# A change to a kernel

A Trainium2 kernel in Tile. Each change is traced through the code before it is run; then its result is given, and at the end why.

## The inputs

From the reference program:

~~~python
kernel_name = 'mk_seq_preln_d2_jaxref_r4_0e266a'
~~~

The reference program's inputs, by name, type and shape:

~~~text
L0_attn_x: float32 [1, 4096, 256]
L0_attn_Wk: float32 [64, 256]
L0_attn_Wv: float32 [64, 256]
L0_attn_Wq: float32 [64, 256]
L0_attn_fast_alpha: float32 []
L0_attn_slow_alpha: float32 []
L0_attn_nm_w1: float32 [128, 64]
L0_attn_nm_b1: float32 [128]
L0_attn_nm_w2: float32 [64, 128]
L0_attn_nm_b2: float32 [64]
L0_attn_ir_w1: float32 [64, 256]
L0_attn_ir_b1: float32 [64]
L0_attn_ir_w2: float32 [1, 64]
L0_attn_ir_b2: float32 [1]
L0_attn_pw: float32 [3, 256]
L0_attn_Wo: float32 [256, 64]
L0_attn_norm_w: float32 [64]
L0_ffn_w_router: float32 [256, 8]
L0_ffn_w1: float32 [8, 256, 1024]
L0_ffn_b1: float32 [8, 1024]
L0_ffn_w2: float32 [8, 1024, 256]
L0_ffn_b2: float32 [8, 256]
L1_attn_time_decay: float32 [256]
L1_attn_time_first: float32 [256]
L1_attn_W_tm: float32 [256, 768]
L1_attn_g1: float32 [256]
L1_attn_b1: float32 [256]
L1_attn_tmk: float32 [1, 1, 256]
L1_attn_tmv: float32 [1, 1, 256]
L1_attn_tmr: float32 [1, 1, 256]
L1_attn_W_cm: float32 [256, 1024]
L1_attn_W_cp: float32 [1024, 256]
L1_attn_g2: float32 [256]
L1_attn_b2: float32 [256]
L1_attn_cmk: float32 [1, 1, 256]
L1_attn_cmr: float32 [1, 1, 256]
L1_ffn_w1_w: float32 [1024, 256]
L1_ffn_w1_s: float32 [1024]
L1_ffn_w2_w: float32 [1024, 256]
L1_ffn_w2_s: float32 [1024]
L1_ffn_h1_w: float32 [1024, 1024]
L1_ffn_h1_s: float32 [1024]
L1_ffn_h2_w: float32 [1024, 1024]
L1_ffn_h2_s: float32 [1024]
L1_ffn_w3_w: float32 [256, 1024]
L1_ffn_w3_s: float32 [256]
~~~

## The kernel

This version passes the check below. Parts that the changes do not touch are left out, as marked.

~~~python
from contextlib import ExitStack
import concourse.bass as bass
import concourse.tile as tile
from concourse import mybir
from concourse.masks import make_identity
from concourse._compat import with_exitstack
F32 = mybir.dt.float32
I32 = mybir.dt.int32
F32R = mybir.dt.float32r
AF = mybir.ActivationFunctionType
ALU = mybir.AluOpType
AX = mybir.AxisListType
P = 128
S = 4096
D = 256
DS = 64
FF = 1024
NE = 8
TB = 512
NB = S // TB
NT = TB // P
PJ = 3 * DS + 3
SL = 256
NSLOT = 2 * S // SL + NE - 1
# ... lines 25 to 28 left out
_COLS = {}
# ... lines 30 to 39 left out
def mk_seq_kernel(ctx: ExitStack, tc: tile.TileContext, a: dict, out: bass.AP):
    nc = tc.nc
    const = ctx.enter_context(tc.tile_pool(name="const", bufs=1))
    ps = ctx.enter_context(tc.tile_pool(name="ps", bufs=1, space=bass.MemoryType.PSUM))
    def psa(shape, name):
        return ps.tile(shape, F32, tag="a", name=name, bufs=3)
    def psb(shape, name):
        return ps.tile(shape, F32, tag="b", name=name, bufs=3)
    def psc(shape, name):
        return ps.tile(shape, F32, tag="c", name=name, bufs=1)
    vec = const.tile([P, NV], F32, name="vec")
    ident = const.tile([P, P], F32, name="ident")
# ... lines 52 to 54 left out
    dram = ctx.enter_context(tc.tile_pool(name="dram", bufs=1, space=bass.MemoryType.DRAM))
    moe_c = ctx.enter_context(tc.tile_pool(name="moe_c", bufs=1))
    ctx_a = ExitStack()
    ac = ctx_a.enter_context(tc.tile_pool(name="ac", bufs=1))
    X = []
# ... lines 60 to 68 left out
    def col(name, i=0, rows=P):
        o, _ = _COLS[name]
# ... lines 71 to 78 left out
    def load_rows(pool, name, w):
        k, n = w.shape
        t = pool.tile([P, k // P, n], F32, name=name)
        nc.sync.dma_start(out=t, in_=w.rearrange("(c p) n -> p c n", p=P))
        return t
    w_pj = ac.tile([P, 2, PJ], F32, name="w_pj")
    for o, nm in ((0, "WkT"), (DS, "WqT"), (2 * DS, "WvT"), (3 * DS, "pwT")):
# ... lines 86 to 90 left out
    for o, nm in ((0, "WvT"), (DS, "ir_w1T")):
# ... lines 92 to 94 left out
    irb = ac.tile([P, 1], F32, name="irb")
    o, _ = _COLS["ir_b1"]
    nc.sync.dma_start(out=irb[DS:], in_=a["vecs"][:DS, o : o + 1])
    w_ir2 = ac.tile([P, 1], F32, name="w_ir2")
    nc.gpsimd.memset(w_ir2, 0.0)
    nc.sync.dma_start(out=w_ir2[DS:], in_=a["ir_w2T"])
    w_nm1 = ac.tile([P, P], F32, name="w_nm1")
    nc.gpsimd.memset(w_nm1, 0.0)
    nc.sync.dma_start(out=w_nm1[:DS], in_=a["nm_w1T"])
    w_nm2 = ac.tile([P, DS], F32, name="w_nm2")
    nc.sync.dma_start(out=w_nm2, in_=a["nm_w2T"])
    one = ac.tile([P, 1], F32, name="one")
    nc.gpsimd.memset(one, 1.0)
    w_o = ac.tile([DS, D], F32, name="w_o")
    nc.sync.dma_start(out=w_o, in_=a["WoT"])
    for b in range(1, NB):
        load_x(b)
    w_rt = load_rows(ac, "w_rt", a["w_router"])
# ... lines 113 to 120 stand in the diff
            for _, _, _, step in sorted(self.steps, key=lambda s: s[:3]):
                step()
    MIX, OUT, FEED, REST = range(4)
    def layernorm(pool, srcs, dst, nm):
        n = len(srcs)
# ... lines 126 to 128 left out
        for i, s in enumerate(srcs):
# ... lines 130 to 132 left out
        nc.scalar.activation(sd, mv[:, :, 1], AF.Sqrt, bias=eps5)
        nc.vector.reciprocal(rs, sd)
        for i, s in enumerate(srcs):
            nc.vector.tensor_scalar(
                dst[:, i, :], s, mv[:, i, 0:1], rs[:, i : i + 1], ALU.subtract, ALU.mult
            )
    def to_features(src, nt, evac, nm):
        for c in range(2):
            pt = psa([P, nt * P], f"{nm}_pt{c}")
            for i in range(nt):
                nc.tensor.transpose(
                    pt[:, i * P : (i + 1) * P], src[:, i, c * P : (c + 1) * P], ident
                )
            evac(c, pt)
# ... lines 147 to 153 stand in the diff
    al = cols("alpha")
    oma = ac.tile([P, 2], F32, name="oma")
    nc.vector.tensor_scalar(oma, al, -1.0, 1.0, ALU.mult, ALU.add)
    ones = ac.tile([P, P + 1], F32, name="ones")
    nc.gpsimd.memset(ones, 1.0)
    cmask = ac.tile([P, 2, P], F32, name="cmask")
    ncmaskT = ac.tile([P, 2, P], F32, name="ncmaskT")
    qdec = ac.tile([P, P], F32, name="qdec")
    kend = ac.tile([P, 2], F32, name="kend")
    ndec = ac.tile([P, 2], F32, name="ndec")
    aend = ac.tile([P, 1], F32, name="aend")
    with tc.tile_pool(name="pow", bufs=1) as tmp:
        shift1 = tmp.tile([P, P + 1], F32, name="shift1")
        nc.gpsimd.affine_select(
            out=shift1, in_=ones, pattern=[[1, P + 1]], compare_op=ALU.is_equal, fill=0.0,
            base=-1, channel_multiplier=-1,
# ... lines 170 to 173 left out
        for f in range(2):
# ... lines 175 to 190 left out
            pd = psa([P, P], f"pd{f}")
            nc.tensor.transpose(pd, pw[:, :P], ident)
            nc.vector.tensor_scalar(ndec[:, f : f + 1], pd[:, 0:1], -1.0, None, ALU.mult)
    before = ac.tile([P, NE, NE], F32, name="before")
    nc.gpsimd.affine_select(
        out=before, in_=ones[:, : NE * NE].rearrange("p (i j) -> p i j", i=NE),
        pattern=[[1, NE], [-1, NE]], compare_op=ALU.is_gt, fill=0.0, base=0,
        channel_multiplier=0,
    )
    mhalf4 = ac.tile([P, NT, 2], F32, name="mhalf4")
    nc.gpsimd.memset(mhalf4, -0.5)
    KQ = []
    for q in range(2):
        t = ac.tile([P, NT, 4, DS], F32, name=f"kq{q}")
        nc.gpsimd.memset(t[:, :, 1, :], 0.0)
        KQ.append(t)
    HS = []
    for q in range(3):
        t = ac.tile([P, P], F32, name=f"h{q}")
        nc.gpsimd.memset(t, 0.0)
        HS.append(t)
    TT = S // P
# ... lines 213 to 225 stand in the diff
    nc.gpsimd.iota(
        ebase, pattern=[[S, NE]], base=0, channel_multiplier=0,
# ... lines 228 to 240 stand in the diff
        base=0, channel_multiplier=-1,
    )
    def send(inst):
        i = inst.ins if hasattr(inst, "ins") else inst
        tc.add_to_no_dep_group("sent", i)
# ... lines 246 to 248 left out
    plan = Plan()
    zs = [{} for _ in range(NB)]
    memory = {"ns": None, "n": 0}
    def moments(b, z, key, i):
        if i == 0:
            z["st"] = a2.tile([P, NT, 6], F32, tag=f"{key}_st", name=f"{key}_st_{b}")
            z["mv"] = a2.tile([P, NT, 2], F32, tag=f"{key}_mv", name=f"{key}_mv_{b}")
        nc.vector.bn_stats(out=z["st"][:, i, :], in_=X[b][:, i, :])
# ... lines 257 to 266 left out
    def flipped(z, c, nm):
        pt = z["pt"] = psb([P, TB], f"{nm}_pt{c}")
# ... lines 269 to 272 left out
    def project(b):
# ... lines 274 to 284 left out
        def flip(c):
            flipped(y, c, f"xnT_{b}")
        def keep(c):
            if c == 0:
                y["xnT"] = a1.tile([P, 2, TB], F32, tag="xnT", name=f"xnT_{b}")
            nc.scalar.copy(y["xnT"][:, c, :], y["pt"])
# ... lines 291 to 319 left out
            y["ph"] = psb([P, TB], f"ph_{b}")
            nc.tensor.matmul(y["ph"], w_nm1, y["vh"], start=True, stop=True)
# ... lines 322 to 339 left out
        def gates():
# ... lines 341 to 345 left out
        def squares():
            y["sq"] = a1.tile([P, NT, 2, DS], F32, tag="sq", name=f"sq_{b}")
# ... lines 348 to 352 left out
            nc.vector.tensor_reduce(rn, y["sq"], AX.X, ALU.add)
# ... lines 354 to 411 left out
        for t, rank, fn in (
            *((-42 + i / 2, REST, lambda i=i: mom(i)) for i in range(NT)), (-40.5, REST, roots),
            *((-38 + i / 2, REST, lambda i=i: norm(i)) for i in range(NT)),
            (-34, MIX, lambda: flip(0)), (-33.5, REST, lambda: keep(0)),
            (-33, MIX, lambda: flip(1)), (-32.5, REST, lambda: keep(1)),
            (-31, MIX, lambda: tokens_(0)), (-30.5, REST, lambda: keep_tokens(0)),
# ... lines 418 to 428 left out
    def factors(b, i):
# ... lines 430 to 432 left out
        def flip():
            y["pk"] = psb([P, 2, P], f"pk_{t_}")
            for g in range(2):
                nc.tensor.transpose(
                    y["pk"][:, g, :], z["KQ"][:, i, 2 * g : 2 * g + 2, :].rearrange("p g d -> p (g d)"),
                    ident,
                )
        def keep():
            y["kq"] = a2.tile([P, 2, P], F32, tag="kqT", name=f"kqT_{t_}")
            nc.scalar.copy(y["kq"], y["pk"])
# ... lines 443 to 460 left out
        def turn(j):
            y["pt"] = psb([P, 2, P], f"pt{j}_{t_}")
            for f in range(2):
                nc.tensor.transpose(y["pt"][:, f, :], y["L"][:, f, 0, :], ident)
# ... lines 465 to 539 left out
        for t, rank, fn in (
            (-13, MIX, flip), (-12.75, OUT, keep), (-12.5, OUT, decayed), (-9, MIX, gram),
            (-8.75, OUT, lower), (-6, MIX, lambda: turn(0)), (-5.75, OUT, lambda: keep_turn(0)),
            (26, MIX, flip_d), (26.25, OUT, keep_d), (31, MIX, write), (31.25, OUT, keep_write),
            (33, MIX, carry), (33.25, OUT, keep_carry), (34, MIX, read),
        ):
# ... lines 546 to 554 left out
    def finish(b):
# ... lines 556 to 586 left out
        def neural():
            ns = z["ns"] = a2.tile([DS, TB], F32, tag="ns", name=f"ns_{b}")
# ... lines 589 to 594 left out
        def reads():
            w2 = a1.tile([P, NT, 2, DS], F32, tag="w2", name=f"w2_{b}")
# ... lines 597 to 610 left out
        def add_neural():
            on = y["on"] = a1.tile([P, NT, DS], F32, tag="on", name=f"on_{b}")
# ... lines 613 to 620 left out
            nc.vector.tensor_reduce(rm, y["on"], AX.X, ALU.add)
# ... lines 622 to 627 left out
            y["po"] = psb([DS, TB], f"po_{b}")
            for i in range(NT):
                nc.tensor.transpose(y["po"][:, i * P : (i + 1) * P], y["o"][:, i, :], ident)
# ... lines 631 to 636 left out
            y["px"] = psb([P, 2, D], f"px_{b}_{g}")
# ... lines 638 to 646 left out
        for t, rank, fn in (
            (56, REST, errors), (56.5, REST, offsets), (57, REST, squares), (57.5, REST, scaled),
            (59.5, REST, surprise), (61.5, REST, spread), (60.5, REST, reads), (61.5, REST, reads2),
            (63, MIX, flip_u), (63.5, REST, updates),
            (65, REST, neural), (68, MIX, flip_n), (68.5, REST, add_neural), (70, REST, squares_o),
            (71, REST, roots_o), (73, REST, norm_o), (75, MIX, flip_o), (75.5, REST, keep_o),
# ... lines 653 to 656 left out
    def route(b):
        y = {}
        bs = slice(b * NT, (b + 1) * NT)
# ... lines 660 to 673 left out
        def flip(c):
            flipped(y, c, f"xr_{b}")
        def keep(c):
            if c == 0:
                y["xT"] = a1.tile([P, 2, TB], F32, tag="xnT", name=f"xrT_{b}")
            nc.scalar.copy(y["xT"][:, c, :], y["pt"])
# ... lines 680 to 707 left out
        def ranks():
# ... lines 709 to 712 left out
            nc.vector.tensor_reduce(y["rk"], gt, AX.X, ALU.add)
        def chosen():
            y["mask"] = a2.tile([P, NT, NE], F32, tag="mask", name=f"mask_{b}")
            nc.vector.tensor_scalar(y["mask"], y["rk"], 1.5, None, ALU.is_lt)
            for q in range(2):
                nc.vector.tensor_scalar(sel[:, q, bs, :], y["rk"], float(q), None, ALU.is_equal)
        def counts():
            y["pc"] = psb([P, 2, NT, NE], f"pc_{b}")
            for q, w in ((0, earlier), (1, ones[:, :P])):
# ... lines 722 to 725 left out
        def places():
            pc = y["pc"]
            pos = a2.tile([P, NT, NE], F32, tag="pos", name=f"pos_{b}")
            for i in range(NT):
                nc.vector.tensor_tensor(pos[:, i, :], pc[:, 0, i, :], run, ALU.add)
                nc.vector.tensor_tensor(run, pc[:, 1, i, :], run, ALU.add)
            sp = a2.tile([P, 2, NT, NE], F32, tag="sp", name=f"sp_{b}")
            nc.vector.tensor_tensor(
                sp, sel[:, :, bs, :], bcast(pos.unsqueeze(1), [P, 2, NT, NE]), ALU.mult
# ... lines 735 to 740 stand in the diff
                send(
                    nc.gpsimd.indirect_dma_start(
                        out=xe_d,
                        out_offset=bass.IndirectOffsetOnAxis(ap=placei[:, q, t : t + 1], axis=0),
                        in_=y["xn"][:, i, :], in_offset=None,
                    )
                )
        def gates():
            sg = a2.tile([P, 2, NT, NE], F32, tag="sp", name=f"sg_{b}")
            nc.vector.tensor_tensor(
                sg, sel[:, :, bs, :], bcast(y["pr"].unsqueeze(1), [P, 2, NT, NE]), ALU.mult
            )
            nc.vector.tensor_reduce(gate[:, :, bs], sg, AX.X, ALU.add)
        for t, rank, fn in (
            *((i / 2, REST, lambda i=i: mom(i)) for i in range(NT)), (1.5, REST, roots),
            *((3.5 + i / 2, REST, lambda i=i: norm(i)) for i in range(NT)),
            (6, MIX, lambda: flip(0)), (6.5, REST, lambda: keep(0)),
            (7, MIX, lambda: flip(1)), (7.5, REST, lambda: keep(1)),
# ... lines 759 to 765 stand in the diff
        project(b)
        for i in range(NT):
            factors(b, i)
        finish(b)
        route(b)
    on = mybir.EngineType
# ... lines 772 to 887 stand in the diff
    )
    CH = 1024
    flag = moe_c.tile([P, 1], F32, name="flag")
    flagi = moe_c.tile([1, 1], I32, name="flagi")
    FFP = [(nm, src, j, CH // n, n) for nm, src, k, n in FFW for j in range(0, k, CH // n)]
# ... lines 893 to 928 stand in the diff
    mhalf = moe_c.tile([P, 2, NI], F32, name="mhalf")
    nc.gpsimd.memset(mhalf, -0.5)
    def root_of(rs, var):
        nc.vector.tensor_scalar(rs, var, LN_EPS, None, ALU.add)
# ... lines 933 to 935 left out
    def tokens(d, n):
        return d[n * TC : (n + 1) * TC, :].rearrange("(i p) d -> p i d", p=P)
    TURN = 22
    WHEN = dict(
        load=2, gathers=(-2, -1, 0, 1), combine=12, moments=13, roots=13, norm_a=14, norm_i=14,
        flip_a=16, keep_a=16, flip_i=17, keep_i=17, project=(19, 26, 34), share=(18, 25, 33),
        mix=(20, 27, 35),
        maxima=26, steps=27, decays=28, sums=29, logs=30, differences=31, sides=32, weights=34,
        gates=37, values=36, state=37, total=38, invert=(41, 42, 43, 43), divide=44, gated=45,
        result=46,
        flip_back=48, moments_c=50, roots_c=50, norm_c=51.5, shares=53, flip_c=54, keep_c=54,
# ... lines 947 to 953 stand in the diff
        at = plan.at
        omt = cc.tile([P, 6], F32, name="omt")
        nc.vector.tensor_scalar(omt, cols("tm"), -1.0, 1.0, ALU.mult, ALU.add)
        omk = cc.tile([P, 2], F32, name="omk")
# ... lines 958 to 961 left out
        for nm, start in (("m", NEG_INF), ("s", 0.0), ("bb", NEG_INF), ("aa", 0.0)):
            carry[nm] = cc.tile([P, 2, 1], F32, name=f"carry_{nm}")
            nc.gpsimd.memset(carry[nm], start)
        zs = [{} for _ in range(NC)]
        def stats(srcs, nm, part):
# ... lines 967 to 969 left out
            for i, x in enumerate(srcs):
# ... lines 971 to 980 left out
        def flipped(src, nm):
            pt = psb([P, 2, TC], nm)
            for c in range(2):
                for i in range(NI):
                    nc.tensor.transpose(
                        pt[:, c, i * P : (i + 1) * P], src[:, i, c * P : (c + 1) * P], ident
                    )
            return pt
        def fetch(n):
            z = zs[n]
            def load():
                if n == 0:
                    z["x"] = cc.tile([P, NI, D], F32, name="xt_0")
                else:
                    z["x"] = c2.tile([P, NI, D], F32, tag="x", name=f"xt_{n}", bufs=5)
                nc.sync.dma_start(out=z["x"], in_=tokens(x1_d, n))
            def gather(q, i):
                if q == 0 and i == 0:
                    z["yg"] = c1.tile([P, 2, NI, D], F32, tag="yg", name=f"yg_{n}")
# ... lines 1000 to 1006 stand in the diff
            for q in range(2):
                for i in range(NI):
                    at(base + WHEN["gathers"][2 * q + i], REST, lambda q=q, i=i: gather(q, i))
        def time_mix(n):
            z = zs[n]
            base = TURN * n
# ... lines 1013 to 1045 left out
            def keep_i():
                xiT = z["xiT"] = c2.tile([P, 2, TC], F32, tag="fT", name=f"xiT_{n}")
                for c in range(2):
                    nc.scalar.activation(
                        xiT[:, c, :], z["pi"][:, c, :], AF.Identity, scale=col("g1", c),
                        bias=col("b1", c),
# ... lines 1052 to 1084 left out
        def wkv(n):
            z = zs[n]
            base = TURN * n
# ... lines 1088 to 1094 left out
            def keep(nm, y):
                nc.vector.tensor_copy(carry[nm], y[:, :, -1:])
# ... lines 1097 to 1104 left out
            def steps():
# ... lines 1106 to 1149 left out
            def gates():
# ... lines 1151 to 1196 left out
        def channel_mix(n, turn):
            z = zs[n]
            base = TURN * turn
# ... lines 1200 to 1218 left out
            def flip():
                z["pc"] = flipped(z["xn"], f"xcT_{n}")
            def keep():
                xnT = z["xnT"] = c2.tile([P, 2, TC], F32, tag="fT", name=f"xcT_{n}")
                for c in range(2):
                    nc.scalar.activation(
                        xnT[:, c, :], z["pc"][:, c, :], AF.Identity, scale=col("g2", c),
                        bias=col("b2", c),
                    )
            def shares():
                z["xk"] = c1.tile([P, 2, TC], F32, tag="xk", name=f"xk_{n}")
# ... lines 1230 to 1236 left out
            def up(g, h):
                pk = z["pk", g, h] = psb([P, 2, TC], f"pcm_{n}_{g}_{h}")
                for u in range(2):
                    j = 4 * g + 2 * u + h
                    for c in range(2):
                        nc.tensor.matmul(
                            pk[:, u, :], w_cm[:, c, j * P : (j + 1) * P], z["xnT"][:, c, :],
                            start=(c == 0), stop=(c == 1),
                        )
# ... lines 1246 to 1262 left out
            def down(c, half):
                if c == 0 and half == 0:
                    z["pv"] = psc([P, 2, TC], f"pcp_{n}")
                for q in range(NF // 2):
                    g, h, u = half, q // 2, q % 2
                    j = 4 * g + 2 * u + h
                    nc.tensor.matmul(
                        z["pv"][:, c, :], w_cp[:, j, c * P : (c + 1) * P], z["k2"][:, g, h, u, :],
                        start=(half == 0 and q == 0), stop=(half == 1 and q == NF // 2 - 1),
                    )
# ... lines 1273 to 1279 left out
            def flip_out():
                z["py"] = psb([P, NI, D], f"py_{n}")
                for i in range(NI):
                    for c in range(2):
                        nc.tensor.transpose(
                            z["py"][:, i, c * P : (c + 1) * P], z["y"][:, c, i * P : (i + 1) * P],
                            ident,
# ... lines 1287 to 1289 left out
            for rank, name, step in (
                (MIX, "flip_back", flip_back), (REST, "moments_c", moments), (REST, "roots_c", roots),
                (REST, "norm_c", norm), (MIX, "flip_c", flip), (REST, "keep_c", keep),
                (REST, "shares", shares), (REST, "share_r", share_r), (OUT, "gate_r", gate_r),
                (REST, "gated_c", gated), (REST, "total_c", total), (MIX, "flip_out", flip_out),
                (REST, "result_c", result),
            ):
                at(base + WHEN[name], rank, step)
            for (g, h), t in zip(((0, 0), (0, 1), (1, 0), (1, 1)), WHEN["up"]):
                at(base + t, MIX, lambda g=g, h=h: up(g, h))
                for q, step in ((1, mix), (2, relu), (2, square)):
# ... lines 1301 to 1327 stand in the diff
            ]
        def product(pp, w, x, k, kk):
            for u in range(2):
                nc.tensor.matmul(
                    pp, w, x[u][:, k, :], start=(k == 0 and u == 0), stop=(k == kk - 1 and u == 1)
                )
        def split(out, jj, h, copy):
            copy(out[0][:, jj, :], h)
            nc.vector.tensor_tensor(out[1][:, jj, :], h, out[0][:, jj, :].bitcast(F32), ALU.subtract)
        def chunk(n, x, base):
            z = {"part": {}}
            def moments():
                st = d2.tile([P, NI, 6], F32, tag="st", name=f"ln5_st_{n}", bufs=1)
                mv = z["mv"] = d2.tile([P, NI, 2], F32, tag="mv", name=f"ln5_mv_{n}", bufs=1)
# ... lines 1342 to 1344 left out
            def roots():
                z["rs"] = d2.tile([P, NI], F32, tag="rs", name=f"ln5_rs_{n}", bufs=1)
# ... lines 1347 to 1354 left out
            def flip():
                z["pt"] = psf([P, 2, TC], f"xfT_{n}")
                for c in range(2):
                    for i in range(NI):
                        nc.tensor.transpose(
                            z["pt"][:, c, i * P : (i + 1) * P],
                            z["xn"][:, i, c * P : (c + 1) * P], ident,
                        )
            def keep():
                xT = z["x"] = halves("x", [P, 2, TC], f"xf_{n}", 1)
                nc.scalar.copy(xT[0], z["pt"])
                nc.vector.tensor_tensor(xT[1], z["pt"], xT[0].bitcast(F32), ALU.subtract)
            def fetch(q):
                w = d2.tile([P, FF], F32R, tag="part", name=f"part_{n}_{q}", bufs=4)
                if q < NF:
                    src = a["h2T"][:, q * P : (q + 1) * P]
                else:
                    src = a["w3T"][(q - NF) * FF // 2 : (q - NF + 1) * FF // 2, :]
                v = z["part"][q] = w.rearrange("p (c n) -> p c n", n=src.shape[1])
                nc.gpsimd.dma_start(out=v, in_=src.rearrange("(c p) n -> p c n", p=P))
# ... lines 1375 to 1425 left out
            def store():
                nc.vector.tensor_tensor(z["ot"], z["ot"], x(), ALU.add)
                nc.sync.dma_start(out=tokens(out, n), in_=z["ot"])
# ... lines 1429 to 1447 left out
    def ff_whole(own):
        d1 = own.enter_context(tc.tile_pool(name="d1", bufs=1))
        d2 = own.enter_context(tc.tile_pool(name="d2", bufs=2))
# ... lines 1451 to 1457 left out
        for b in range(NB):
# ... lines 1459 to 1477 left out
            for nm, src in (("sh1", "h1T"), ("sh2", "h2T")):
                nxt = d2.tile([P, NF, TB], F32, tag="h", name=f"g{nm}_{b}")
                for j in range(NF):
                    w = part(src, NF, j, P, b)
                    pp = psa([P, TB], f"pg{nm}_{b}_{j}")
                    for k in range(NF):
                        nc.tensor.matmul(
                            pp, w[:, k, :], cur[:, k, :], start=(k == 0), stop=(k == NF - 1)
# ... lines 1486 to 1488 left out
            ot = d1.tile([P, NT, D], F32, tag="ot", name=f"og_{b}")
            for i in range(NT):
                pp = psb([P, D], f"pg3_{b}_{i}")
                for k in range(NF):
                    nc.tensor.matmul(
                        pp, cur[:, k, i * P : (i + 1) * P], w3s[:, k, :],
                        start=(k == 0), stop=(k == NF - 1),
                    )
                nc.vector.tensor_tensor(ot[:, i, :], pp, cols("s3"), ALU.mult)
                nc.gpsimd.tensor_tensor(ot[:, i, :], ot[:, i, :], xb[:, i, :], ALU.add)
# ... lines 1499 to 1526 stand in the diff
    import concourse.tile as _tile
    from concourse import mybir as _mybir
    from concourse.bass_utils import run_bass_kernel_spmd as _run
    g = {k: _np.asarray(v) for k, v in inputs.items()}
    def chunks(v):
        return v.reshape(-1, P).T
# ... lines 1533 to 1537 left out
    parts = {
        "alpha": _np.concatenate([spread(g[A0 + "fast_alpha"]), spread(g[A0 + "slow_alpha"])], axis=1),
        "ir_b1": padded(g[A0 + "ir_b1"]),
        "ir_b2": spread(g[A0 + "ir_b2"]),
        "nm_b1": chunks(g[A0 + "nm_b1"]),
        "nm_b2": padded(g[A0 + "nm_b2"]),
        "norm_w": padded(g[A0 + "norm_w"]),
        "b1e": chunks(g[M0 + "b1"]),
        "wd": chunks(g[A1 + "time_decay"]),
        "wu": chunks(g[A1 + "time_first"]),
# ... lines 1548 to 1599 left out
~~~

## The check

Each version is built for the chip and then run in the instruction-level simulator with its race detector on. The run must end, and the outputs must be finite and agree with the reference within bounds. A version can fail by a data race, a semaphore race, a deadlock, NaN or inf, wrong values, a read of memory that it has not written, or a refusal by the build. The simulator fills memory that was never written with NaN and refuses most reads of bytes that still belong to an earlier tile. Tile gives a tile its slot at its first write; tiles of one tag take their slots in the order in which the code first writes them, while other ready work may be reordered; a deadlock over slots is found when the kernel is built. The race detector takes semaphore waits and drains, with what follows from them, as order. Queue order serves between TensorE's matmuls and transposes, except in the row-tile case below; on another engine it does not order a compute instruction's write after an earlier compute instruction's read, whatever the distance. It also counts as data races, when nothing orders them, two engines on one PSUM bank and 32-partition quadrant, reads included; two matmuls from different row tiles of one tiling mode into one bank and quadrant; and two Pool instructions in which different Q7 cores both read or both write the same 16 partitions, the cores being counted from each operand's start partition. A wait on an engine's compute instruction covers its earlier compute instructions. Most reads of SBUF or PSUM bytes last written under another tensor's name are refused, padding included.

## Change 1, to the kernel above

~~~diff
--- before.py
+++ after.py
@@ -113,8 +113,8 @@
     def bcast(ap, shape):
         return ap.to_broadcast(shape)
     class Plan:
-        def __init__(self):
-            self.steps = []
+        def __init__(self, steps=()):
+            self.steps = list(steps)
         def at(self, time, rank, step):
             self.steps.append((time, rank, len(self.steps), step))
         def run(self):
@@ -147,7 +147,7 @@
     x1_d = dram.tile([S, D], F32, name="x1_d")
     x2_d = dram.tile([S, D], F32, name="x2_d")
     xe_d = dram.tile([NE * S, D], F32, name="xe_d")
-    ys_d = dram.tile([NSLOT * SL, D], F32, name="ys_d")
+    ys_d = dram.tile([NE * S, D], F32, name="ys_d")
     NF = FF // P
     a1 = ctx_a.enter_context(tc.tile_pool(name="a1", bufs=1))
     a2 = ctx_a.enter_context(tc.tile_pool(name="a2", bufs=2))
@@ -213,13 +213,14 @@
     sel = ac.tile([P, 2, TT, NE], F32, name="sel")
     gate = moe_c.tile([P, 2, TT], F32, name="gate")
     place = ac.tile([P, 2, TT], F32, name="place")
-    placei = ac.tile([P, 2, TT], I32, name="placei")
+    placei = moe_c.tile([P, 2, TT], I32, name="placei")
     run = ac.tile([P, NE], F32, name="run")
     zero = ac.tile([P, D], F32, name="zero")
     nc.gpsimd.memset(zero, 0.0)
-    for r in range(NE * S // (8 * P)):
+    for r in range(2 * NE * S // (8 * P)):
+        d, r = (xe_d, ys_d)[r * 8 * P // (NE * S)], r % (NE * S // (8 * P))
         nc.sync.dma_start(
-            out=xe_d[r * 8 * P : (r + 1) * 8 * P, :].rearrange("(p r) d -> p r d", r=8),
+            out=d[r * 8 * P : (r + 1) * 8 * P, :].rearrange("(p r) d -> p r d", r=8),
             in_=bcast(zero.unsqueeze(1), [P, 8, D]),
         )
     ebase = ac.tile([P, NE], F32, name="ebase")
@@ -228,13 +229,15 @@
         allow_small_or_imprecise_dtypes=True,
     )
     nc.gpsimd.tensor_copy(run, ebase)
-    step = ac.tile([P, S // SL], F32, name="step")
     sid = ac.tile([P, NSLOT], F32, name="sid")
-    eid = ac.tile([P, NE], F32, name="eid")
-    for t, pat in ((step, [[SL, S // SL]]), (sid, [[1, NSLOT]]), (eid, [[1, NE]])):
-        nc.gpsimd.iota(
-            t, pattern=pat, base=0, channel_multiplier=0, allow_small_or_imprecise_dtypes=True
-        )
+    nc.gpsimd.iota(
+        sid, pattern=[[1, NSLOT]], base=0, channel_multiplier=0, allow_small_or_imprecise_dtypes=True
+    )
+    slots = ac.tile([P, NSLOT], F32, name="slots")
+    nc.gpsimd.memset(slots, 0.0)
+    begun = ac.tile([P, 1], F32, name="begun")
+    nc.gpsimd.memset(begun, 0.0)
+    started = {"n": begun}
     earlier = ac.tile([P, P], F32, name="earlier")
     nc.gpsimd.affine_select(
         out=earlier, in_=ones[:, :P], pattern=[[1, P]], compare_op=ALU.is_gt, fill=0.0,
@@ -735,6 +738,45 @@
             )
             nc.vector.tensor_reduce(place[:, :, bs], sp, AX.X, ALU.add)
             nc.vector.tensor_copy(placei[:, :, bs], place[:, :, bs])
+        def firsts():
+            y["sc"] = a2.tile([P, 2, NT], F32, tag="sc", name=f"sc_{b}")
+            nc.vector.tensor_scalar(y["sc"], place[:, :, bs], 1.0 / SL, None, ALU.mult)
+            si = a2.tile([P, 2, NT], I32, tag="si", name=f"si_{b}")
+            nc.vector.tensor_copy(si, y["sc"])
+            y["sf"] = a2.tile([P, 2, NT], F32, tag="sf", name=f"sf_{b}")
+            nc.vector.tensor_copy(y["sf"], si)
+            nc.vector.tensor_tensor(y["sf"], y["sf"], y["sc"], ALU.is_equal)
+        def count_firsts():
+            y["pf"] = psb([P, 2, 2 * NT], f"pfs_{b}")
+            for q, w in ((0, earlier), (1, ones[:, :P])):
+                nc.tensor.matmul(
+                    y["pf"][:, q, :], w, y["sf"].rearrange("p q i -> p (q i)"), start=True, stop=True
+                )
+        def numbers():
+            pf = y["pf"]
+            after = a2.tile([P, 2 * NT], F32, tag="after", name=f"after_{b}")
+            nc.vector.tensor_tensor_scan(
+                after, ones[:, : 2 * NT], pf[:, 1, :], started["n"], ALU.mult, ALU.add
+            )
+            started["n"] = after[:, 2 * NT - 1 :]
+            y["nr"] = a2.tile([P, 2 * NT], F32, tag="nr", name=f"nr_{b}")
+            nc.vector.tensor_tensor(y["nr"], pf[:, 0, :], after, ALU.add)
+            nc.vector.tensor_tensor(y["nr"], y["nr"], pf[:, 1, :], ALU.subtract)
+            nc.vector.tensor_tensor(y["sf"], y["sf"], place[:, :, bs], ALU.mult)
+        def entries():
+            sn = [P, NSLOT, 2 * NT]
+            y["en"] = a1.tile(sn, F32, tag="en", name=f"en_{b}")
+            nc.vector.tensor_tensor(
+                y["en"], bcast(y["nr"].unsqueeze(1), sn), bcast(sid.unsqueeze(2), sn), ALU.is_equal
+            )
+            nc.vector.tensor_tensor(
+                y["en"], y["en"],
+                bcast(y["sf"].rearrange("p q i -> p (q i)").unsqueeze(1), sn), ALU.mult,
+            )
+        def table():
+            es = a2.tile([P, NSLOT], F32, tag="es", name=f"es_{b}")
+            nc.vector.tensor_reduce(es, y["en"], AX.X, ALU.add)
+            nc.vector.tensor_tensor(slots, slots, es, ALU.add)
         def sends(q):
             for i in range(NT):
                 t = b * NT + i
@@ -759,7 +801,8 @@
             (9, MIX, logits), (9.5, REST, below), (12, REST, exps), (14, REST, probs),
             (15, REST, equal), (16, REST, ranks), (17, REST, chosen), (19, MIX, counts),
             (19.5, REST, places), (20.5, REST, lambda: sends(0)), (21.5, REST, lambda: sends(1)),
-            (22, REST, gates),
+            (20.5, REST, firsts), (22, MIX, count_firsts), (22.5, REST, numbers), (23.5, REST, entries),
+            (24.5, REST, table), (25, REST, gates),
         ):
             plan.at(4 * PACE * b + (ROUTE if b < NB - 1 else LAST) + t, rank, fn)
     for b in range(NB):
@@ -772,116 +815,29 @@
     with tc.manual_schedule(engines={on.PE, on.Activation, on.DVE, on.SP}):
         plan.run()
     NS2 = SL // P
-    first_e = ac.tile([P, NE], F32, name="first_e")
-    expi = moe_c.tile([P, NSLOT], I32, name="expi")
-    yi = moe_c.tile([P, 2, TT], I32, name="yi")
-    offi = moe_c.tile([P, NSLOT], I32, name="offi")
+    expi = moe_c.tile([1, NSLOT], I32, name="expi")
+    offi = moe_c.tile([1, NSLOT], I32, name="offi")
     with tc.tile_pool(name="tab", bufs=1) as tab:
-        n_of = tab.tile([P, NE], F32, name="n_of")
-        nc.vector.tensor_tensor(n_of, run, ebase, ALU.subtract)
-        m1 = tab.tile([P, NE, S // SL], F32, name="m1")
+        po = psb([1, NSLOT], "po_t")
+        nc.tensor.matmul(po, ones[:, 0:1], slots, start=True, stop=True)
+        off = tab.tile([1, NSLOT], F32, name="off")
+        nc.vector.tensor_copy(off, po)
+        nc.vector.tensor_copy(offi, off)
+        sn = [1, NSLOT, NE]
+        ge = tab.tile(sn, F32, name="ge")
         nc.vector.tensor_tensor(
-            m1, bcast(n_of.unsqueeze(2), [P, NE, S // SL]),
-            bcast(step.unsqueeze(1), [P, NE, S // SL]), ALU.is_gt,
+            ge, bcast(off.unsqueeze(2), sn), bcast(ebase[0:1].unsqueeze(1), sn), ALU.is_ge
         )
-        ns = tab.tile([P, NE], F32, name="n_slots")
-        nc.vector.tensor_reduce(ns, m1, AX.X, ALU.add)
-        m2 = tab.tile([P, NE, NE], F32, name="m2")
-        nc.vector.tensor_tensor(m2, before, bcast(ns.unsqueeze(1), [P, NE, NE]), ALU.mult)
-        nc.vector.tensor_reduce(first_e, m2, AX.X, ALU.add)
-        end = tab.tile([P, NE], F32, name="end")
-        nc.vector.tensor_tensor(end, first_e, ns, ALU.add)
-        m3 = tab.tile([P, NSLOT, NE], F32, name="m3")
-        nc.vector.tensor_tensor(
-            m3, bcast(sid.unsqueeze(2), [P, NSLOT, NE]),
-            bcast(end.unsqueeze(1), [P, NSLOT, NE]), ALU.is_ge,
-        )
-        es = tab.tile([P, NSLOT], F32, name="es")
-        nc.vector.tensor_reduce(es, m3, AX.X, ALU.add)
-        nc.vector.tensor_scalar(es, es, NE - 1.0, None, ALU.min)
-        nc.vector.tensor_copy(expi, es)
-        base = tab.tile([P, NE], F32, name="base")
-        nc.vector.scalar_tensor_tensor(base, first_e, -float(SL), ebase, ALU.mult, ALU.add)
-        nc.vector.tensor_tensor(
-            m3, bcast(es.unsqueeze(2), [P, NSLOT, NE]), bcast(eid.unsqueeze(1), [P, NSLOT, NE]),
-            ALU.is_equal,
-        )
-        nc.vector.tensor_tensor(m3, m3, bcast(base.unsqueeze(1), [P, NSLOT, NE]), ALU.mult)
-        off = tab.tile([P, NSLOT], F32, name="off")
-        nc.vector.tensor_reduce(off, m3, AX.X, ALU.add)
-        nc.vector.scalar_tensor_tensor(off, sid, float(SL), off, ALU.mult, ALU.add)
-        nc.vector.tensor_scalar(off, off, float(NE * S - SL), None, ALU.min)
-        nc.vector.tensor_copy(offi, off)
-        to = tab.tile([P, NE], F32, name="to")
-        nc.vector.scalar_tensor_tensor(to, first_e, float(SL), ebase, ALU.mult, ALU.subtract)
-        for q in range(2):
-            sq_ = tab.tile([P, TT, NE], F32, tag="sq", name=f"sq_y{q}")
-            nc.vector.tensor_tensor(sq_, sel[:, q], bcast(to.unsqueeze(1), [P, TT, NE]), ALU.mult)
-            sr = tab.tile([P, TT], F32, tag="sr", name=f"sr_y{q}")
-            nc.vector.tensor_reduce(sr, sq_, AX.X, ALU.add)
-            nc.vector.tensor_tensor(sr, sr, place[:, q], ALU.add)
-            nc.vector.tensor_copy(yi[:, q], sr)
+        es = tab.tile([1, NSLOT], F32, name="es")
+        nc.vector.tensor_reduce(es, ge, AX.X, ALU.add)
+        nc.vector.tensor_scalar(expi, es, -1.0, None, ALU.add)
     ctx_a.close()
     ctx_r = ExitStack()
     rw = ctx_r.enter_context(tc.tile_pool(name="rw", bufs=1))
     moe_stack = ExitStack()
-    mw = moe_stack.enter_context(tc.tile_pool(name="mw", bufs=3))
-    mt = moe_stack.enter_context(tc.tile_pool(name="mt", bufs=2))
+    mw = moe_stack.enter_context(tc.tile_pool(name="mw", bufs=2, side="right"))
+    mt = moe_stack.enter_context(tc.tile_pool(name="mt", bufs=2, side="right"))
     OB1 = _COLS["b1e"][0]
-    def slot_up(s):
-        e = nc.values_load(expi[0:1, s : s + 1], engines=[on.SP], min_val=0, max_val=NE - 1)
-        row = nc.values_load(
-            offi[0:1, s : s + 1], engines=[on.Pool], min_val=0, max_val=NE * S - SL
-        )
-        xg = mt.tile([P, NS2, D], F32, tag="xg", name=f"xg_{s}", bufs=3)
-        nc.gpsimd.dma_start(
-            out=xg, in_=xe_d[bass.ds(row, SL), :].rearrange("(i p) d -> p i d", p=P)
-        )
-        w1 = mw.tile([P, 2, FF], F32, tag="w1", name=f"w1_{s}")
-        nc.sync.dma_start(
-            out=w1, in_=a["w1"][bass.ds(e, 1)].rearrange("e (c p) h -> p (e c) h", p=P)
-        )
-        b1 = mw.tile([P, NF], F32, tag="b1", name=f"b1_{s}")
-        nc.sync.dma_start(out=b1, in_=a["vecs"][:, bass.ds(e * NF + OB1, NF)])
-        w2 = mw.tile([P, NF, D], F32, tag="w2", name=f"w2_{s}")
-        nc.sync.dma_start(
-            out=w2, in_=a["w2"][bass.ds(e, 1)].rearrange("e (c p) n -> p (e c) n", p=P)
-        )
-        b2 = mw.tile([P, D], F32, tag="b2", name=f"b2_{s}")
-        nc.sync.dma_start(out=b2, in_=a["b2"][bass.ds(e, 1), :].to_broadcast([P, D]))
-        pt = psa([P, 2, SL], f"pxg_{s}")
-        for c in range(2):
-            for i in range(NS2):
-                nc.tensor.transpose(
-                    pt[:, c, i * P : (i + 1) * P], xg[:, i, c * P : (c + 1) * P], ident
-                )
-        xT = mt.tile([P, 2, SL], F32, tag="xT", name=f"xgT_{s}")
-        nc.vector.tensor_copy(xT, pt)
-        hT = mt.tile([P, NF, SL], F32, tag="hT", name=f"hT_{s}")
-        for h in range(NF):
-            ph = psa([P, SL], f"peh_{s}_{h}")
-            for c in range(2):
-                nc.tensor.matmul(
-                    ph, w1[:, c, h * P : (h + 1) * P], xT[:, c, :],
-                    start=(c == 0), stop=(c == 1),
-                )
-            nc.scalar.activation(
-                hT[:, h, :], ph, AF.Gelu_apprx_tanh, bias=b1[:, h : h + 1]
-            )
-        return w2, b2, hT
-    def slot_down(s, w2, b2, hT):
-        y = mt.tile([P, NS2, D], F32, tag="y", name=f"y_{s}")
-        for i in range(NS2):
-            px = psb([P, D], f"peo_{s}_{i}")
-            for h in range(NF):
-                nc.tensor.matmul(
-                    px, hT[:, h, i * P : (i + 1) * P], w2[:, h, :],
-                    start=(h == 0), stop=(h == NF - 1),
-                )
-            nc.vector.tensor_tensor(y[:, i, :], px, b2, ALU.add)
-        nc.sync.dma_start(
-            out=ys_d[s * SL : (s + 1) * SL, :].rearrange("(i p) d -> p i d", p=P), in_=y
-        )
     FFW = (
         ("w1r", "w1T", 2, FF), ("w2r", "w2T", 2, FF), ("h1r", "h1T", NF, FF), ("h2r", "h2T", NF, FF),
         ("w3r", "w3T", NF, D),
@@ -893,36 +849,130 @@
     odd = mt.tile([P, len(FFP)], F32, name="odd", bufs=1)
     def ff_check(q):
         nm, src, j, kc, n = FFP[q]
-        t = mt.tile([P, kc, n], F32, tag="fft", name=f"fft_{q}")
+        t = mt.tile([P, kc, n], F32, tag="fft", name=f"fft_{q}", bufs=1)
         nc.sync.dma_start(
             out=t, in_=a[src][j * P : (j + kc) * P, :].rearrange("(c p) n -> p c n", p=P)
         )
-        r = mt.tile([P, kc, n], F32R, tag="ffr", name=f"ffr_{q}")
+        r = mt.tile([P, kc, n], F32R, tag="ffr", name=f"ffr_{q}", bufs=1)
         nc.gpsimd.tensor_copy(r, t)
         nc.gpsimd.tensor_tensor(t, t, r.bitcast(F32), ALU.subtract)
         ne = t.rearrange("p c n -> p (c n)")
         nc.scalar.activation(ne, ne, AF.Abs, accum_out=odd[:, q : q + 1])
-    held = None
-    for s in range(NSLOT):
-        now = slot_up(s)
-        if s == 2:
-            w_tm = load_rows(rw, "w_tm", a["W_tm"])
-            w_cm = load_rows(rw, "w_cm", a["W_cm"])
-            w_cp = load_rows(rw, "w_cp", a["W_cp"])
-        if held is not None:
-            slot_down(s - 1, *held)
-        held = now
-        if 0 < s <= len(FFP):
-            ff_check(s - 1)
-        if s == len(FFP) + 1:
-            nc.vector.tensor_scalar(odd, odd, 0.0, None, ALU.not_equal)
-            nc.vector.tensor_reduce(flag, odd, AX.X, ALU.max)
-            pfl = psc([1, P], "pfl")
-            nc.tensor.transpose(pfl, flag, ident)
-            nc.vector.tensor_reduce(flag[0:1, :], pfl, AX.X, ALU.max)
-            nc.vector.tensor_copy(flagi, flag[0:1, :])
-    slot_down(NSLOT - 1, *held)
-    moe_stack.close()
+    def ff_flag():
+        nc.vector.tensor_scalar(odd, odd, 0.0, None, ALU.not_equal)
+        nc.vector.tensor_reduce(flag, odd, AX.X, ALU.max)
+        pfl = psc([1, P], "pfl")
+        nc.tensor.transpose(pfl, flag, ident)
+        nc.vector.tensor_reduce(flag[0:1, :], pfl, AX.X, ALU.max)
+        nc.vector.tensor_copy(flagi, flag[0:1, :])
+    w_tm = rw.tile([P, 2, 3 * D], F32, name="w_tm")
+    w_cm = rw.tile([P, 2, FF], F32, name="w_cm")
+    w_cp = rw.tile([P, NF, D], F32, name="w_cp")
+    SLOT = 2 * NF
+    CUT = 103
+    AMONG = ((0, 0.0), (6, 24.3), (7, 25.5), (8, 28.5), (12, 40.5), (22, 5.0 * SLOT))
+    def among(t):
+        turn, t = t // TURN, t % TURN
+        for (t0, at0), (t1, at1) in zip(AMONG, AMONG[1:]):
+            if t0 <= t < t1:
+                return 16 * SLOT + 5 * SLOT * turn + at0 + (at1 - at0) * (t - t0) / (t1 - t0)
+    def experts():
+        plan = Plan()
+        zs = [{} for _ in range(NSLOT)]
+        def slot(s):
+            z = zs[s]
+            def fetch():
+                e = nc.values_load(expi[0:1, s : s + 1], engines=[on.SP], min_val=0, max_val=NE - 1)
+                z["row"] = nc.values_load(
+                    offi[0:1, s : s + 1], engines=[on.Pool], min_val=0, max_val=NE * S - SL
+                )
+                z["xg"] = mt.tile([P, NS2, D], F32, tag="xg", name=f"xg_{s}", bufs=3)
+                nc.gpsimd.dma_start(
+                    out=z["xg"],
+                    in_=xe_d[bass.ds(z["row"], SL), :].rearrange("(i p) d -> p i d", p=P),
+                )
+                z["w1"] = mw.tile([P, 2, FF], F32, tag="w1", name=f"w1_{s}")
+                nc.sync.dma_start(
+                    out=z["w1"], in_=a["w1"][bass.ds(e, 1)].rearrange("e (c p) h -> p (e c) h", p=P)
+                )
+                z["b1"] = mw.tile([P, NF], F32, tag="b1", name=f"b1_{s}", bufs=3)
+                nc.sync.dma_start(out=z["b1"], in_=a["vecs"][:, bass.ds(e * NF + OB1, NF)])
+                z["e"] = e
+                z["b2"] = mw.tile([P, D], F32, tag="b2", name=f"b2_{s}", bufs=3)
+                nc.sync.dma_start(out=z["b2"], in_=a["b2"][bass.ds(e, 1), :].to_broadcast([P, D]))
+            def fetch2():
+                z["w2"] = mw.tile([P, NF, D], F32, tag="w2", name=f"w2_{s}")
+                nc.sync.dma_start(
+                    out=z["w2"],
+                    in_=a["w2"][bass.ds(z["e"], 1)].rearrange("e (c p) n -> p (e c) n", p=P),
+                )
+            def flip():
+                z["pt"] = psa([P, 2, SL], f"pxg_{s}")
+                for c in range(2):
+                    for i in range(NS2):
+                        nc.tensor.transpose(
+                            z["pt"][:, c, i * P : (i + 1) * P], z["xg"][:, i, c * P : (c + 1) * P],
+                            ident,
+                        )
+            def keep():
+                z["xT"] = mt.tile([P, 2, SL], F32, tag="xT", name=f"xgT_{s}")
+                nc.vector.tensor_copy(z["xT"], z["pt"])
+            def up(h):
+                z["ph", h] = psa([P, SL], f"peh_{s}_{h}")
+                for c in range(2):
+                    nc.tensor.matmul(
+                        z["ph", h], z["w1"][:, c, h * P : (h + 1) * P], z["xT"][:, c, :],
+                        start=(c == 0), stop=(c == 1),
+                    )
+            def gelu(h):
+                if h == 0:
+                    z["hT"] = mt.tile([P, NF, SL], F32, tag="hT", name=f"hT_{s}")
+                nc.scalar.activation(
+                    z["hT"][:, h, :], z["ph", h], AF.Gelu_apprx_tanh, bias=z["b1"][:, h : h + 1]
+                )
+            def down(i, k):
+                if k == 0:
+                    z["px"] = psa([P, D], f"peo_{s}_{i}")
+                for h in (2 * k, 2 * k + 1):
+                    nc.tensor.matmul(
+                        z["px"], z["hT"][:, h, i * P : (i + 1) * P], z["w2"][:, h, :],
+                        start=(h == 0), stop=(h == NF - 1),
+                    )
+            def add(i):
+                if i == 0:
+                    z["y"] = mt.tile([P, NS2, D], F32, tag="y", name=f"y_{s}")
+                nc.vector.tensor_tensor(z["y"][:, i, :], z["px"], z["b2"], ALU.add)
+            def store():
+                nc.gpsimd.dma_start(
+                    out=ys_d[bass.ds(z["row"], SL), :].rearrange("(i p) d -> p i d", p=P), in_=z["y"]
+                )
+            base = SLOT * s
+            plan.at(base - SLOT - NF + 0.5 if s > 1 else s - 20, REST, fetch)
+            plan.at(base - 0.1 if s > 1 else s - 20, REST, fetch2)
+            plan.at(base - NF + 0.5, MIX, flip)
+            plan.at(base - NF + 1, OUT, keep)
+            for h in range(NF):
+                plan.at(base + h, FEED, lambda h=h: up(h))
+                plan.at(base + h + 1, OUT, lambda h=h: gelu(h))
+            base += SLOT + (NF if s < NSLOT - 1 else 0)
+            for i in range(NS2):
+                for k in range(NF // 2):
+                    plan.at(base + 4 * i + k, FEED, lambda i=i, k=k: down(i, k))
+                plan.at(base + 4 * i + 4, OUT, lambda i=i: add(i))
+            plan.at(base + NF, REST, store)
+        for s in range(NSLOT):
+            slot(s)
+        for k, (w, nm) in enumerate(((w_tm, "W_tm"), (w_cm, "W_cm"), (w_cp, "W_cp"))):
+            plan.at(
+                k, REST,
+                lambda w=w, nm=nm: nc.sync.dma_start(
+                    out=w, in_=a[nm].rearrange("(c p) n -> p c n", p=P)
+                ),
+            )
+        for q in range(len(FFP)):
+            plan.at(SLOT / 2 * (q + 2), REST, lambda q=q: ff_check(q))
+        plan.at(SLOT / 2 * (len(FFP) + 4), REST, ff_flag)
+        return plan
     TC = 256
     NC = S // TC
     NI = TC // P
@@ -947,7 +997,7 @@
         up=(57, 58, 60, 61), share_r=60, gate_r=61, down=(66, 67, 68, 69), gated_c=69, total_c=71,
         flip_out=73, result_c=74, done=81,
     )
-    def mixing(own, plan, done):
+    def mixing(own, plan):
         cc = own.enter_context(tc.tile_pool(name="cc", bufs=1))
         c1 = own.enter_context(tc.tile_pool(name="c1", bufs=1))
         c2 = own.enter_context(tc.tile_pool(name="c2", bufs=2))
@@ -1000,7 +1050,7 @@
                 t = n * NI + i
                 nc.gpsimd.indirect_dma_start(
                     out=z["yg"][:, q, i, :], out_offset=None, in_=ys_d,
-                    in_offset=bass.IndirectOffsetOnAxis(ap=yi[:, q, t : t + 1], axis=0),
+                    in_offset=bass.IndirectOffsetOnAxis(ap=placei[:, q, t : t + 1], axis=0),
                 )
             base = TURN * n
             at(base + WHEN["load"], REST, load)
@@ -1301,27 +1351,26 @@
                     at(base + t + q, REST, lambda step=step, g=g, h=h: step(g, h))
             for (c, half), t in zip(((0, 0), (0, 1), (1, 0), (1, 1)), WHEN["down"]):
                 at(base + t, MIX, lambda c=c, half=half: down(c, half))
+        chunks = []
         for n in range(NC):
             fetch(n)
             time_mix(n)
             wkv(n)
             channel_mix(n, n or NC)
-            done(n, lambda z=zs[n]: z["x"], TURN * (n or NC) + WHEN["done"])
+            chunks.append((n, lambda z=zs[n]: z["x"], TURN * (n or NC) + WHEN["done"]))
+        return chunks
     def ff_split(own, plan):
-        fw = own.enter_context(tc.tile_pool(name="fw", bufs=1))
         d2 = own.enter_context(tc.tile_pool(name="d2", bufs=2))
         at = plan.at
-        r = {nm: fw.tile([P, k, n], F32R, name=nm) for nm, _, k, n in FFW[:3]}
+        r = dict(ff_in)
         banks = [0]
         def psf(shape, name):
             banks[0] += 1
             if banks[0] % 4:
                 return psa(shape, name)
             return ps.tile(shape, F32, tag="p", name=name, bufs=1)
-        def load(nm, src):
-            nc.gpsimd.dma_start(out=r[nm], in_=a[src].rearrange("(c p) n -> p c n", p=P))
-        for t, w in ((30, "w1"), (34, "w2"), (52, "h1")):
-            at(t, REST, lambda w=w: load(f"{w}r", f"{w}T"))
+        r["h1r"] = d2.tile([P, NF, FF], F32R, name="h1r", bufs=1)
+        nc.gpsimd.dma_start(out=r["h1r"], in_=a["h1T"].rearrange("(c p) n -> p c n", p=P))
         def halves(tag, shape, nm, bufs=None):
             return [
                 d2.tile(shape, F32R, tag=f"{tag}{u}", name=f"{nm}_{u}", bufs=bufs) for u in ("hi", "lo")
@@ -1499,28 +1548,37 @@
             nc.sync.dma_start(
                 out=out[b * TB : (b + 1) * TB, :].rearrange("(i p) d -> p i d", p=P), in_=ot
             )
+    front = Plan()
+    chunks = mixing(ctx_r, front)
+    ff_in = {nm: rw.tile([P, k, n], F32R, name=nm) for nm, _, k, n in FFW[:2]}
+    for t, (nm, src, _, _) in zip((30, 34), FFW):
+        front.at(
+            t, REST,
+            lambda nm=nm, src=src: nc.gpsimd.dma_start(
+                out=ff_in[nm], in_=a[src].rearrange("(c p) n -> p c n", p=P)
+            ),
+        )
+    front.steps.sort(key=lambda s: s[:3])
+    later = [s for s in front.steps if s[0] >= CUT]
+    both = experts()
+    for t, rank, _, step in front.steps[: len(front.steps) - len(later)]:
+        both.at(among(t), rank, step)
+    with tc.manual_schedule():
+        both.run()
+    moe_stack.close()
+    with ExitStack() as own:
+        plan = Plan(later)
+        chunk = ff_split(own, plan)
+        for n, x, time in chunks:
+            plan.at(time, REST, lambda n=n, x=x: nc.sync.dma_start(out=tokens(x2_d, n), in_=x()))
+            chunk(n, x, time)
+        with tc.manual_schedule():
+            plan.run()
+    ctx_r.close()
     inexact = nc.values_load(flagi, min_val=0, max_val=1)
-    with tc.If(inexact == 1) as exact:
-        with ExitStack() as own:
-            plan = Plan()
-            chunk = ff_split(own, plan)
-            mixing(own, plan, chunk)
-            with tc.manual_schedule():
-                plan.run()
-    with exact.Else():
-        with ExitStack() as own:
-            plan = Plan()
-            mixing(
-                own, plan,
-                lambda n, x, time: plan.at(
-                    time, REST, lambda: nc.sync.dma_start(out=tokens(x2_d, n), in_=x())
-                ),
-            )
-            with tc.manual_schedule():
-                plan.run()
+    with tc.If(inexact > 0):
         with ExitStack() as own:
             ff_whole(own)
-    ctx_r.close()
 def kernel(**inputs):
     import numpy as _np
     import concourse.bacc as _bacc
~~~

### Trace

1. Hunks in order:
- `Plan.__init__` takes steps.
- `ys_d` grows to `[NE * S, D]` and is zeroed with `xe_d`. `placei` moves to `moe_c`.
- `step`, `eid` go; `slots`, `begun`, `started` come.
- `firsts`, `count_firsts`, `numbers`, `entries`, `table` join `route` (pools a1/a2, PSUM tag b).
- `po`, `off`, `ge` give `[1, NSLOT]` `offi`, `expi`.
- `mw`, `mt` go right; `fft`, `ffr` get one buffer.
- `experts()` plans slots through PSUM tag a. `mixing` returns chunks; its gathers use `placei`.
- `ff_split` takes `ff_in`; `h1r` moves to d2. The tail splits steps at CUT = 103 and runs `ff_whole` under `inexact > 0`.

2. Zero fill. Trips run 0..63. r=0 picks index 0, r=31 gives 31744//32768 = 0, r=32 gives 1 with inner r=0, r=63 gives inner 31. The right-hand tuple uses the old r. All 32768 rows of both tensors are written, so a gather over `in_=ys_d` finds no unwritten row.

3. Do `firsts` find slot starts? `place` is at most 32767 and 1/256 is exact. After a cast to int and back, equality holds only for multiples of 256 under either rounding. `counts` uses `mask` over both choices, so each place belongs to one (token, q).

4. `numbers`. `after` is state*1 + pf[:,1,:], an inclusive count. `nr` = earlier in column + inclusive - column total, an exclusive rank. The first start gets 0, and the next block begins at `after[:, 7:]`. Is that `after` overwritten? a2 has two buffers; block b writes the other slot and b+1 waits for the release of b-1, whose readers ended in block b. `begun` is memset to 0. Each DVE instruction has at most one PSUM tensor input, which is legal; the Trainium skill's PSUM page forbids two.

5. `count_firsts` makes two matmuls with start in one bank. The second clears written bits, not data, and the first is a finished single-matmul group. The eight columns per q are disjoint.

6. `entries` and `table`. A non-first token has sf=0. Each partition adds its place at its rank, and `slots` sums eight blocks. `po` adds 128 partitions with one nonzero at most, so it is exact. Starts number at most 8192/256 + 7 = 39 = NSLOT. Unused entries give off=0, expert 0: the same rows recomputed with the same values. For off=4096 the `ge` count is 2, minus 1 is expert 1; for 32512 it is 7. Both registers stay in bounds. `slots` is memset, and `sid` and `ebase` are written before use.

7. `placei` holds e*S + position; stores go to `ys_d[bass.ds(row, SL)]` in that layout, so the gather rows match. The tile outlives `ctx_a` in `moe_c`.

8. Does a gather come before its slot's store? Tile orders only accesses already in program order. Chunk 0's first gather is at t=-2: turn -1, t=20, at 256 - 80 + 72.1 = 248.1. A store for slot s stands at 16s+32, so s=0..13 precede. Block 0 starts at most 4+7 = 11 slots. Chunk 2: 408.1, slots up to 23, needed 15. Chunk 4: 568.1, slots up to 33, needed 19. From chunk 5, t=108 is past CUT and all slots are done. The early reads are covered for any routing.

9. Store against gather on `ys_d`: both are Pool DMAs on one DRAM tile. The Trainium skill's DMA page states that one queue does not order such a pair; the tracked dependency puts a semaphore wait between them. The `sent` no-dependency group wraps only sends into `xe_d`.

10. Buffers in `experts`. `w1` (2): fetch(s) at 16s-23.5, last read of s-2 at 16s-25. `w2` (2): 16s-0.1 against 16s-1. `hT` (2): 16s+1 against 16s-1. `y`: s-2 is stored at 16s before its add at 16s+28. `b2` (3): fetch(s) at 16s-23.5, but `add(1)` of s-3 reads at 16s-16. Is this a deadlock? SP stops at `b2_3` (24.5) until `add(1)` of slot 0 at 32. That add needs `w2_0`, issued at -20, `hT_0` and PE downs at 24..31. The flip of slot 2 between them needs `xg_2`, issued at 8.5. The ff_check at 24 precedes the blocked DMA and the one at 32 follows the add by rank. `w2_2` at 31.9 is first read at 56. No instruction before the add needs SP's later ones, so SP stalls and resumes. Mixing's x load at 264.1 is read only at combine, 296.5. The last slot: `b2_38` at 584.5, `b2_35` freed at 592, used at 628; no cycle.

11. PSUM tag a, three banks. Each step evacuates `ph` at h+1 OUT before the next FEED. In the down phase `px` and `pt` are live together. `add(0)` at +4 OUT precedes `down(1,0)` FEED, so `z["px"]` is the old tile. The last slot's downs at 624 follow slot 37's, ended at 624 OUT. Any tag a uses of mixing's own would fall in left-out lines and cannot be counted; printed mixing steps use b and c. `pfl` on c is at 208, before mixing begins.

12. `among` rises within a turn and meets 80 at t=22, so front order is kept. t=102 gives about 624. `Plan(later)` keeps old indices while new ones start at len(later). Ties may interleave chunk and mixing steps, but each chunk's own indices still rise. The earliest chunk time is 22+81 = 103, so no chunk step is needed before CUT, and all `x()` values exist when called.

13. Lifetimes. `w_tm`, `w_cm`, `w_cp` load at 0, 1, 2 before 248. `ff_in` lives in `rw` and is loaded at t=30, 34. `h1r` takes its own DMA in d2 after the moe pools close. Expert space: mw 16384+16384+96+3072 = 35936, mt 6144+4096+16384+4096+4096+4096 plus `odd` is about 39000. It shares time with mixing, as ff_split's larger pool does; the full total needs left-out tiles.

14. Tail. `ff_split` writes `out`, and `x2_d` is stored for every chunk. If the weights are inexact, `ff_whole` rewrites `out`; if exact, hi/lo products with exact F32R weights stand. `flagi` is in `moe_c`, written at 208, and survives.

15. Weighing: no certain fault was met. The riskiest new access is the early gather from `ys_d`, closed by the slot count in step 8 and the dependency in step 9. What remains is tag a pressure and the space of mixing in unprinted lines. A pass is the forecast.

Verdict before the run: it passes the check (chance of passing: 72 in 100).

### Result

The version passed the check.

## Why change 1 passed

A near version deadlocked:

~~~text
DeadlockException: Deadlock detected!
Tile y_2_10512 (needed by I-10513, InstTensorScalarPtr from kernel.py::1324) is waiting for a slot of tag 'xk' of pool 'c1' (bufs=1); all of that tag's slots are held by xk_2_10109.
Tile px2_3_10517 (needed by I-10518, InstMatmult from kernel.py::1255) is waiting for a slot of tag 'c' of pool 'ps' (bufs=1); all of that tag's slots are held by pcp_2_10381.
If the tiles on a line above must be live at the same time, raise bufs= for their tag or give some of them another tag.
  line 1662, in kernel: with _tile.TileContext(nc) as tc:
~~~

From that version to this one:

~~~diff
--- before.py
+++ after.py
@@ -218,7 +218,8 @@
     zero = ac.tile([P, D], F32, name="zero")
     nc.gpsimd.memset(zero, 0.0)
-    for r in range(NE * S // (8 * P)):
+    for r in range(2 * NE * S // (8 * P)):
+        d, r = (xe_d, ys_d)[r * 8 * P // (NE * S)], r % (NE * S // (8 * P))
         nc.sync.dma_start(
-            out=xe_d[r * 8 * P : (r + 1) * 8 * P, :].rearrange("(p r) d -> p r d", r=8),
+            out=d[r * 8 * P : (r + 1) * 8 * P, :].rearrange("(p r) d -> p r d", r=8),
             in_=bcast(zero.unsqueeze(1), [P, 8, D]),
         )
@@ -1358,5 +1359,5 @@
             channel_mix(n, n or NC)
             chunks.append((n, lambda z=zs[n]: z["x"], TURN * (n or NC) + WHEN["done"]))
-        return chunks, zs
+        return chunks
     def ff_split(own, plan):
         d2 = own.enter_context(tc.tile_pool(name="d2", bufs=2))
@@ -1549,5 +1550,5 @@
             )
     front = Plan()
-    chunks, zs = mixing(ctx_r, front)
+    chunks = mixing(ctx_r, front)
     ff_in = {nm: rw.tile([P, k, n], F32R, name=nm) for nm, _, k, n in FFW[:2]}
     for t, (nm, src, _, _) in zip((30, 34), FFW):
@@ -1566,26 +1567,17 @@
         both.run()
     moe_stack.close()
-    left = [dict(z) for z in zs]
-    inexact = nc.values_load(flagi, min_val=0, max_val=1)
-    with tc.If(inexact == 0) as exact:
-        with ExitStack() as own:
-            plan = Plan(later)
-            chunk = ff_split(own, plan)
-            for c in chunks:
-                chunk(*c)
-            with tc.manual_schedule():
-                plan.run()
-    for z, was in zip(zs, left):
-        z.clear()
-        z.update(was)
-    with exact.Else():
+    with ExitStack() as own:
         plan = Plan(later)
+        chunk = ff_split(own, plan)
         for n, x, time in chunks:
             plan.at(time, REST, lambda n=n, x=x: nc.sync.dma_start(out=tokens(x2_d, n), in_=x()))
+            chunk(n, x, time)
         with tc.manual_schedule():
             plan.run()
+    ctx_r.close()
+    inexact = nc.values_load(flagi, min_val=0, max_val=1)
+    with tc.If(inexact > 0):
         with ExitStack() as own:
             ff_whole(own)
-    ctx_r.close()
 def kernel(**inputs):
     import numpy as _np
~~~

The place where it could most easily break is the cut at `CUT = 103`: steps before it allocate tiles that steps after it still read. For chunk 2, `shares` allocates `xk_2` at 44 + 53 = 97, while `total` stands at 44 + 71 = 115. The readers of `xk_2` and the line that writes `y_2` are left out; the message shows that `y_2` takes the slot of tag `xk`.

The near version put the same `later` list in both arms of an If, restoring the dicts with `z.update(was)`. Both arms then replayed the remaining readers of the `xk_2` allocated before the cut; that such readers lie past the cut is inferred, since their lines are left out. Its release depends on all its accessors, those in the second arm included. In the first arm, `y_2` needed the one slot of tag `xk`, which `xk_2` still held. The message names that pair. `px2_3` waiting for `pcp_2` is likely a consequence: the reader of `pcp_2` stands at or behind the stalled `y_2` instruction. That the stall was in the first arm is likely, since the message does not name the arm.

This version has one `plan = Plan(later)`, one `plan.run()` and no branch around them, so `xk_2` has its last reader before `y_2` is written. Only `ff_whole` stays under `tc.If(inexact > 0)`. The release rule comes from the documented Tile release (it depends on all accessors), the held slots from the message. The zero fill of `ys_d` also differs, but this message does not test it.

On a chip. No chip run of this version is shown, and a pass in the simulator leaves that open.

The trace in hindsight. Steps 8, 10 and 12 carried the forecast. Step 12 saw the cut and the single `Plan(later)`, but no step asked which `bufs=1` tiles stay live across it. The near version failed there, so the reasons cover that risk only in part.

Recounted: first gather 248.1 with stores through slot 13 at 240; slot limits 11, 15 and 19; `b2_3` at 24.5 against `add(1)` at 32; 35936 bytes for `mw`.

Step 13's "as ff_split's larger pool does" was a guess: that pool's full size is in left-out lines. Steps 11 and 13 left tag a and the space open. The pass settles both for the build, and likewise that the stalls of step 10 resolve.

To carry over. When a list of scheduled steps is cut and its tail replayed in two branches, check each single-buffer tile allocated before the cut: accessors in the other branch keep its slot held. Run once with no branch around it, the tail does not deadlock over such a tile's slot if the tile's last accessor comes before the next first write of its tag.
